# A change to a kernel

A Trainium2 kernel in raw Bass. Each change is traced through the code before it is run; then its result is given, and at the end why.

## The inputs

From the reference program:

~~~python
kernel_name = 'mk_hybrid_d1_jaxref_r8_4f3e2b'
~~~

The reference program's inputs, by name, type and shape:

~~~text
L0_attn_a_x: float32 [2, 1024, 128]
L0_attn_a_Wq1: float32 [128, 128]
L0_attn_a_Wq2: float32 [128, 128]
L0_attn_a_Wk1: float32 [128, 128]
L0_attn_a_Wk2: float32 [128, 128]
L0_attn_a_Wv: float32 [128, 256]
L0_attn_a_Wc: float32 [256, 128]
L0_attn_a_lq1: float32 [16, 8]
L0_attn_a_lk1: float32 [16, 8]
L0_attn_a_lq2: float32 [16, 8]
L0_attn_a_lk2: float32 [16, 8]
L0_attn_b_Wq: float32 [128, 1024]
L0_attn_b_Wk: float32 [128, 1024]
L0_attn_b_Wv: float32 [128, 1024]
L0_attn_b_Wo: float32 [1024, 128]
L0_attn_b_Wa: float32 [128, 16]
L0_attn_b_ba: float32 [16]
L0_ffn_router_w: float32 [8, 128]
L0_ffn_w_gate: float32 [8, 128, 512]
L0_ffn_w_up: float32 [8, 128, 512]
L0_ffn_w_down: float32 [8, 512, 128]
~~~

## The kernel

This version passes the check below. Parts that the changes do not touch are left out, as marked.

~~~python
import math
from contextlib import ExitStack
import concourse.bass as bass
from concourse import mybir
F32 = mybir.dt.float32
BF16 = mybir.dt.bfloat16
U32 = mybir.dt.uint32
ALU = mybir.AluOpType
ACT = mybir.ActivationFunctionType
AX = mybir.AxisListType
P = 128
LAMBDA_INIT = 0.8 - 0.6 * math.exp(-0.3 * (2 - 1))
# ... lines 13 to 17 left out
class Chain:
    def __init__(self, eng, sem, base=0):
        self.eng, self.sem, self.n, self.base = eng, sem, 0, base
    def link(self, ins):
        self.n += 1
        ins.then_inc(self.sem, 1)
        self.eng.wait_ge(self.sem, self.base + self.n)
def from_(t, lo):
    return not isinstance(t, int) or t >= lo
def over_pairs(eng, lo, hi, body, width=2):
    for s in range(lo, hi):
        body(s, s % width)
def layer_norm(nc, tag, X, XN, XNT, ident, NT, x_loaded=None, on_pool=None, on_pe=None, on_sync=None,
               tp=None, on_dve=None):
    with ExitStack() as ctx:
# ... lines 33 to 39 left out
        dve_step = nc.alloc_semaphore(f"{tag}_dve_step")
        var_ready = nc.alloc_semaphore(f"{tag}_var_ready")
        sd_ready = nc.alloc_semaphore(f"{tag}_sd_ready")
        xn_ready = nc.alloc_semaphore(f"{tag}_xn_ready")
        tp_ready = nc.alloc_semaphore(f"{tag}_tp_ready")
        tp_free = nc.alloc_semaphore(f"{tag}_tp_free")
        block = ctx.enter_context(nc.Block())
        if on_pool is not None:
            @block.gpsimd
            def _(pool):
                on_pool()
        if on_sync is not None:
            @block.sync
            def _(sp):
                on_sync(sp)
        @block.vector
        def _(dve):
            chain = Chain(dve, dve_step)
            if on_dve is not None:
                on_dve()
            for t in range(NT):
                if x_loaded is not None and t % 4 == 0:
                    dve.wait_ge(x_loaded[t // 4], 16)
                last = nc.vector.bn_stats(stats[:, t, :], X[:, t, :])
            chain.link(last)
            for t in range(NT):
                last = nc.vector.bn_aggr(mv[:, t, :], stats[:, t, :])
            chain.link(last)
            nc.vector.tensor_scalar_add(ve[:], mv[:, :, 1], LN_EPS).then_inc(var_ready, 1)
            dve.wait_ge(sd_ready, 1)
            chain.link(nc.vector.reciprocal(rstd[:], sd[:]))
            for t in range(NT):
                nc.vector.tensor_scalar(XN[:, t, :], X[:, t, :], mv[:, t, 0:1], rstd[:, t:t + 1],
                                        ALU.subtract, ALU.mult).then_inc(xn_ready, 1)
        @block.scalar
        def _(act):
            act.wait_ge(var_ready, 1)
            nc.scalar.activation(sd[:], ve[:], ACT.Sqrt).then_inc(sd_ready, 1)
            for q in range(NT // 4):
                act.wait_ge(tp_ready, q + 1)
                nc.scalar.activation(XNT[:, q * 512:(q + 1) * 512], tp[:, q % 2, :], ACT.Copy).then_inc(tp_free, 1)
        @block.tensor
        def _(pe):
            for t in range(NT):
                q = t // 4
                if t % 4 == 0 and q >= 2:
                    pe.wait_ge(tp_free, q - 1)
                pe.wait_ge(xn_ready, t + 1)
                last = nc.tensor.transpose(tp[:, q % 2, (t % 4) * P:(t % 4 + 1) * P], XN[:, t, :], ident[:])
                if t % 4 == 3:
                    last.then_inc(tp_ready, 1)
                if on_pe is not None and t % 4 == 3 and q:
                    pe.wait_ge(tp_free, q)
                    for j in range(4 * q - 4, 4 * q):
                        on_pe(j)
            if on_pe is not None:
                pe.wait_ge(tp_free, NT // 4)
                for j in range(NT - 4, NT):
                    on_pe(j)
def diff_attention(nc, X, W3, ident, identb, io, scratch, load_next):
    NB, NTOK, D, H, HS = 2, 1024, 128, 16, 8
    NT = NB * NTOK // P
# ... lines 102 to 111 left out
    with ExitStack() as ctx:
        def sb(name, shape, dt=F32):
            return ctx.enter_context(nc.sbuf_tensor(name, shape, dt))
        def sem(name):
            return nc.alloc_semaphore(name)
# ... lines 117 to 122 left out
        turned_over = nc.alloc_semaphore("a_turned_over")
        QS, KS = (W3[:, i * half:(i + 1) * half].bitcast(BF16).rearrange("p (s h n) -> p s h n", s=NQ, h=2)
                  for i in range(2))
        g_loaded = [nc.alloc_semaphore(f"g_loaded{i}") for i in range(NQ)]
        parts_stored = [nc.alloc_semaphore(f"a_parts_stored{b}") for b in range(NB)]
# ... lines 128 to 138 left out
        with ExitStack() as c2:
# ... lines 140 to 142 left out
            w_turned = nc.alloc_semaphore("a_w_turned")
# ... lines 144 to 148 left out
            w_loaded = nc.alloc_semaphore("a_w_loaded")
            x_loaded = [nc.alloc_semaphore(f"a_x_loaded{i}") for i in range(4)]
# ... lines 151 to 156 left out
            with ExitStack() as c3:
                XN = c3.enter_context(nc.sbuf_tensor("a_XN", [P, NT, D], F32))
                vpad = nc.alloc_semaphore("a_vpad")
                rows_set = nc.alloc_semaphore("a_rows_set")
                mask_zero = nc.alloc_semaphore("a_mask_zero")
                def load_inputs(sp):
                    xv = io["x"].rearrange("b (t p) d -> p (b t) d", p=P)
                    for c in range(4):
                        sp.dma_start(X[:, 4 * c:4 * c + 4, :], xv[:, 4 * c:4 * c + 4, :]).then_inc(x_loaded[c], 16)
# ... lines 166 to 170 left out
                def fill_rows():
                    nc.gpsimd.memset(maskb[:], 0.0).then_inc(mask_zero, 1)
                    nc.gpsimd.wait_ge(mask_zero, 1)
                    nc.gpsimd.affine_select(out=maskb[:], in_=maskb[:], compare_op=ALU.is_ge, fill=NEG, base=0,
                                            pattern=[[0, 4], [-1, P]], channel_multiplier=1).then_inc(rows_set, 1)
# ... lines 176 to 182 left out
            def s2(name):
                return nc.alloc_semaphore(name)
# ... lines 185 to 189 left out
            with nc.Block() as block:
                @block.tensor
                def _(pe):
                    pe.wait_ge(w_loaded, 16 * 9)
                    pe.wait_ge(w_turned, 1)
                    for n, (att, qk, b, c) in enumerate(items):
                        if n >= 3:
                            pe.wait_ge(rest_ready, n - 2)
                        nc.tensor.matmul(pp[:, n % 3, :], WP[:, 2 * att + qk, :],
                                         XNT[:, b * NTOK + c * 512:b * NTOK + c * 512 + 512],
                                         start=True, stop=True).then_inc(qk_ready, 1)
                        t = n
                        if t >= 2:
                            pe.wait_ge(v_free, t - 1)
                        nc.tensor.matmul(pv[:, t % 2, 0:2 * P], XNT[:, t * P:(t + 1) * P], WV[:],
                                         start=True, stop=True).then_inc(v_ready, 1)
                @block.scalar
                def _(act):
                    act.wait_ge(lsum_ready, 1)
                    nc.scalar.activation(le[:], ls[:], ACT.Exp).then_inc(lexp_ready, 1)
                    for n in range(len(items) + 1):
                        if n < len(items):
                            act.wait_ge(qk_ready, n + 1)
                            nc.scalar.activation(part_of(n, 0), pp[:, n % 3, :], ACT.Copy).then_inc(p0_ready, 1)
                        if n:
                            act.wait_ge(rest_ready, n)
                            nc.scalar.activation(part_of(n - 1, 1), rest[:, (n - 1) % 3, :], ACT.Copy)\
                              .then_inc(p1_ready, 1)
                @block.vector
                def _(dve):
# ... lines 220 to 225 left out
                    nc.vector.reduce_sum(ls[:], lp[:], AX.X).then_inc(lsum_ready, 1)
# ... lines 227 to 229 left out
                    for n in range(len(items)):
# ... lines 231 to 233 left out
                        nc.vector.tensor_tensor(rest[:, n % 3, :], pp[:, n % 3, :], part_of(n, 0),
                                                ALU.subtract).then_inc(rest_ready, 1)
# ... lines 236 to 244 left out
                def _(pool):
                    for n in range(len(items)):
                        pool.wait_ge(p1_ready, n + 1)
                        nc.gpsimd.tensor_tensor(part_of(n, 2), rest[:, n % 3, :], part_of(n, 1),
                                                ALU.subtract).then_inc(p2_ready, 1)
                @block.sync
                def _(sp):
                    sp.wait_ge(rows_set, 1)
                    for dst, src in ((identx, identb), (maskx, maskb)):
                        for base in HALF:
                            sp.dma_start(dst[64 - base:128 - base], src[base:base + 64]).then_inc(turned_over, 16)
                    for n, (att, qk, b, c) in enumerate(items):
                        if c == 0:
                            continue
                        sp.wait_ge(p2_ready, n + 1)
                        for part in range(3):
                            dst = QK[qk, part, :, b * 8:(b + 1) * 8, :, att, :]
                            sp.dma_start(dst.rearrange("d g h n -> d (g h) n"), parts[:, n // 2, part])\
                              .then_inc(parts_stored[b], 16)
                        if n == len(items) // 2 + 3:
                            sp.wait_ge(parts_stored[0], NSTORED)
                            load_operands(sp, 0, 0)
        with ExitStack() as c2:
            def s2(name):
                return nc.alloc_semaphore(name)
# ... lines 270 to 324 left out
            with nc.Block() as block:
                @block.sync
                def _(sp):
                    sp.wait_ge(const_s, 1)
                    def m_store(g):
                        sp.wait_ge(s1_free, slot_of["turn", g, 0] + 1)
                        for a, base in enumerate(HALF):
                            for t in range(2):
                                sp.dma_start(QS[base + KR + t:base + KR + t + 1, g % NQ]
                                             .rearrange("o h (k q) -> o (h k) q", q=P),
                                             mrow[2 * KB * a:2 * KB * (a + 1), t]).then_inc(m_rows, 16)
                    load_operands(sp, 1, 1)
                    load_operands(sp, 2, 2)
                    sp.wait_ge(parts_stored[1], NSTORED)
                    m_store(0)
                    for g in range(1, G):
                        m_store(g)
                        if g + 2 < G:
                            sp.wait_ge(s2_done, g * N2 * U)
                            load_operands(sp, g + 2, (g + 2) % NQ)
# ... lines 345 to 448 left out
                def _(act):
                    for b in range(NB):
                        act.wait_ge(parts_stored[b], NSTORED)
                    def sums_out(g, c):
                        act.wait_ge(pv_done, g * N2 + (N2 if c else END0 + 1))
                        nc.scalar.activation(OT[:, g, c * 512:(c + 1) * 512], PV[:], ACT.Copy).then_inc(pv_free, 1)
                    for n in range(G * N2):
                        g, i = divmod(n, N2)
                        for u in range(U):
                            j = n * U + u
                            act.wait_ge(s2_done, j + 1)
                            if n >= 4 and u == 0:
                                act.wait_ge(pv_done, n - 3 + (1 if (n - 4) % N2 == 2 else 0))
                            nc.scalar.activation(PB[:, j % NPB, :], S2[:, j % 3, :], ACT.Exp, scale=SC).then_inc(exp_done, 1)
                        if i == END0 + VALUE_LAG:
                            sums_out(g, 0)
                        if i == VALUE_LAG - 1 and g:
                            sums_out(g - 1, 1)
                    sums_out(G - 1, 1)
                @block.gpsimd
                def _(pool):
                    for g in range(G):
                        for i, k in masked:
                            n = g * N2 + i
                            pool.wait_ge(exp_done, (n + 1) * U)
                            first, col = n * U % NPB, t2[i][k][3]
                            tri = PB[:, first:first + U, col:col + P]
                            nc.gpsimd.affine_select(out=tri, in_=tri, compare_op=ALU.is_ge, fill=0.0, base=0,
                                                    pattern=[[0, U], [1, P]], channel_multiplier=-1).then_inc(mask_done, 1)
# ... lines 478 to 522 left out
        with ExitStack() as c2:
            def sb2(name, shape, dt=F32):
                return c2.enter_context(nc.sbuf_tensor(name, shape, dt))
            def s2(name):
                return nc.alloc_semaphore(name)
# ... lines 528 to 543 left out
            with nc.Block() as block:
                @block.sync
                def _(sp):
                    sp.dma_start(WC[:], io["Wc"].rearrange("(k p) n -> p k n", p=P)).then_inc(wc_loaded, 16)
                    load_next(sp)
# ... lines 549 to 582 left out
                def _(act):
                    for k in range(NP + 4):
                        _, p1, p2, _, p4, _ = stages(k)
                        if p2 is not None:
                            act.wait_ge(var_ready, p2 + 1)
                            nc.scalar.activation(sd[:, p2 % NB2], var[:, p2 % NB2], ACT.Sqrt).then_inc(sd_ready, 1)
                        if p4 is not None:
                            act.wait_ge(yt_done, p4 + 1)
                            nc.scalar.activation(ynT[:], YT[:], ACT.Copy).then_inc(ynt_ready, 1)
                        if p1 is not None:
                            act.wait_ge(yc_ready, p1 + 1)
                            nc.scalar.activation(sq[:, p1 % NB2], yc[:, p1 % NB2], ACT.Square).then_inc(sq_ready, 1)
                @block.gpsimd
                def _(pool):
                    def over_values(ap):
                        return ap.unsqueeze(3).to_broadcast([P, 16, 2, 16])
                    for k in range(NP + 3):
# ... lines 600 to 612 left out
                        if p0 is not None:
                            b = p0 % NB2
                            pool.wait_ge(tp_free, 2 * p0 + 2)
                            nc.gpsimd.tensor_tensor(y1[:, b], y1[:, b], y2[:, b], ALU.subtract).then_inc(y_ready, 1)
                @block.vector
                def _(dve):
                    chain = Chain(dve, c_step)
                    lam_b = lam[:].rearrange("p (k h) -> p k h", h=2)
                    def divide(pr):
                        for t in range(2):
# ... lines 623 to 625 left out
                            chain.link(nc.vector.tensor_tensor(rd[:, q, :, 1], rd[:, q, :, 1], lam_b, ALU.mult))
                            for a, y in ((0, y1), (1, y2)):
                                last = nc.vector.tensor_tensor(
                                    y[:, b, q], TP[:, q, :, a, 0:16],
                                    rd[:, q, :, a].unsqueeze(3).to_broadcast([P, 8, 2, 16]), ALU.mult)
                            last.then_inc(tp_free, 1)
                    for k in range(NP + 5):
                        p0, p1, p2, p3, _, p5 = stages(k)
                        if p3 is not None:
# ... lines 635 to 637 left out
                            nc.vector.tensor_scalar(rs[:, b], rs[:, b], 1.0 - LAMBDA_INIT, None, ALU.mult)\
                              .then_inc(rs_ready, 1)
                        if p2 is not None:
                            b = p2 % NB2
                            dve.wait_ge(sq_ready, p2 + 1)
                            chain.link(nc.vector.reduce_sum(var[:, b], sq[:, b], AX.X))
                            nc.vector.tensor_scalar(var[:, b], var[:, b], 1.0 / 16, LN_EPS, ALU.mult, ALU.add)\
                              .then_inc(var_ready, 1)
                        if p1 is not None:
                            b = p1 % NB2
                            dve.wait_ge(y_ready, p1 + 1)
                            chain.link(nc.vector.reduce_sum(mean[:, b], y1[:, b], AX.X))
                            nc.vector.tensor_scalar(mean[:, b], mean[:, b], 1.0 / 16, None, ALU.mult)\
                              .then_inc(mean_ready, 1)
                        if p0 is not None:
                            divide(p0)
                        if p5 is not None:
                            dve.wait_ge(oc_done, p5 + 1)
                            xs = X[:, 2 * p5:2 * p5 + 2, :].rearrange("p t d -> p (t d)")
                            nc.vector.tensor_tensor(xs, xs, OC[:, 0:2 * P], ALU.add).then_inc(x_added, 1)
class Router:
    E, TOPK, FF = 8, 2, 512
    NT = 16
    SLOTS = NT * TOPK + E - 1
def load_experts(nc, sp, W3, io, loaded):
    E, FF = Router.E, Router.FF
# ... lines 664 to 669 left out
def moe(nc, tag, X, W3, ident, io, scratch, experts_loaded, prefetch, store=None):
    E, FF, NT, SLOTS = Router.E, Router.FF, Router.NT, Router.SLOTS
    FK = FF // P
    NTOK, ROWS = NT * P, 2 * NT * P
    XD, YD = scratch["xn"], scratch["yd"]
# ... lines 675 to 677 left out
    with ExitStack() as ctx:
        def sb(name, shape, dt=F32):
            return ctx.enter_context(nc.sbuf_tensor(f"{tag}_{name}", shape, dt))
        def sem(name):
            return nc.alloc_semaphore(f"{tag}_{name}")
        wts = sb("wts", [P, 2, NT])
        source = sb("source", [P, SLOTS], U32)
        target = sb("target", [P, SLOTS], U32)
        etab = sb("etab", [1, SLOTS], U32)
        with ExitStack() as c2:
            def sb2(name, shape, dt=F32):
                return c2.enter_context(nc.sbuf_tensor(f"{tag}_{name}", shape, dt))
            def s2(name):
                return nc.alloc_semaphore(f"{tag}_{name}")
# ... lines 692 to 698 left out
            ios = sb2("ios", [1, SLOTS])
# ... lines 700 to 709 left out
            sover = sb2("sover", [1, SLOTS, E])
            sef = sb2("sef", [1, SLOTS])
            iol = sb2("iol", [P, P], BF16)
            iop = sb2("iop", [P, 1])
            spare = sb2("spare", [P, SLOTS])
            pair = sb2("pair", [P, 2 * NT])
            iosl = sb2("iosl", [P, SLOTS])
            slot_oh = sb2("slot_oh", [P, 2 * NT, SLOTS])
            place_oh = sb2("place_oh", [P, 2 * NT, P], BF16)
# ... lines 719 to 725 stand in the diff
            rw_loaded, const_r, r_step, lg_done, z_ready, ex_ready, m_ready, rc_done, xn_stored, slotted, marked, placed, iv_done = map(
                s2, ("rw_loaded", "const_r", "r_step", "lg_done", "z_ready", "ex_ready", "m_ready", "rc_done", "xn_stored",
                     "slotted", "marked", "placed", "iv_done"))
            def constants():
                nc.gpsimd.iota(ioe[:], [[1, E]], base=0, channel_multiplier=0,
                               allow_small_or_imprecise_dtypes=True).then_inc(const_r, 1)
                nc.gpsimd.iota(iot[:], [[P, NT]], base=0, channel_multiplier=0,
                               allow_small_or_imprecise_dtypes=True).then_inc(const_r, 1)
                nc.gpsimd.iota(ios[:], [[1, SLOTS]], base=0, channel_multiplier=0,
                               allow_small_or_imprecise_dtypes=True).then_inc(const_r, 1)
                nc.gpsimd.iota(iosl[:], [[1, SLOTS]], base=0, channel_multiplier=0,
                               allow_small_or_imprecise_dtypes=True).then_inc(const_r, 1)
                nc.gpsimd.iota(iol[:], [[1, P]], base=0, channel_multiplier=0,
# ... lines 739 to 745 stand in the diff
                nc.gpsimd.memset(ones[:], 1.0).then_inc(const_r, 1)
                nc.gpsimd.memset(tri[:], 1.0).then_inc(const_r, 1)
                nc.gpsimd.wait_ge(const_r, 10)
                nc.gpsimd.affine_select(out=tri[:], in_=tri[:], compare_op=ALU.is_gt, fill=0.0, base=0,
                                        pattern=[[1, P]], channel_multiplier=-1).then_inc(const_r, 1)
            def load_router(sp):
                with nc.allow_non_contiguous_dma("router weights, 4 KiB"):
                    sp.dma_start(RW[:], io["router_w"].rearrange("e d -> d e")).then_inc(rw_loaded, 16)
# ... lines 754 to 760 left out
            layer_norm(nc, tag + "_ln", X, XN, XNT, ident, NT, None, constants, logits, load_router)
            with nc.Block() as block:
                @block.sync
                def _(sp):
                    sp.dma_start(XD[:, :].rearrange("(t p) d -> p t d", p=P), XN[:]).then_inc(xn_stored, 16)
                    sp.wait_ge(xn_stored, 16)
                @block.tensor
                def _(pe):
                    pe.wait_ge(const_r, 11)
                    pe.wait_ge(m_ready, 1)
                    Mf = M[:].rearrange("p t e -> p (t e)")
                    nc.tensor.matmul(RC[:, 0].rearrange("p t e -> p (t e)"), tri[:], Mf, start=True, stop=True)
                    nc.tensor.matmul(RC[:, 1].rearrange("p t e -> p (t e)"), ones[:], Mf, start=True, stop=True)\
                      .then_inc(rc_done, 1)
                    pe.wait_ge(marked, 2)
                    for i in range(2 * NT):
                        if i % 8 == 0:
                            pe.wait_ge(placed, i // 8 + 1)
                        last = nc.tensor.matmul(IV[:, 0:2 * SLOTS], place_oh[:, i], marks[:, i].rearrange("p a s -> p (a s)"),
                                                start=(i == 0), stop=(i == 2 * NT - 1))
                    last.then_inc(iv_done, 1)
                @block.scalar
                def _(act):
                    act.wait_ge(z_ready, 1)
                    nc.scalar.activation(ex[:], z[:], ACT.Exp).then_inc(ex_ready, 1)
                    act.wait_ge(slotted, 1)
                    nc.scalar.activation(marks[:, :, 1], slot_oh[:], ACT.Copy, scale=iop[:, 0:1]).then_inc(marked, 1)
                @block.vector
                def _(dve):
# ... lines 790 to 794 left out
                    chain.link(nc.vector.reduce_max(lmax[:], lg, AX.X))
                    nc.vector.tensor_tensor(z[:], lg, per_tile(lmax[:]), ALU.subtract).then_inc(z_ready, 1)
                    dve.wait_ge(ex_ready, 1)
                    chain.link(nc.vector.reduce_sum(lsum[:], ex[:], AX.X))
                    chain.link(nc.vector.reciprocal(lrec[:], lsum[:]))
                    chain.link(nc.vector.tensor_tensor(prob[:], ex[:], per_tile(lrec[:]), ALU.mult))
# ... lines 801 to 805 left out
                    nc.vector.tensor_tensor(wsum[:], top[:, :, 0], top[:, :, 1], ALU.add)
# ... lines 807 to 809 left out
                    for k in range(2):
                        nc.vector.tensor_tensor(wts[:, k], top[:, :, k], wrec[:], ALU.mult)
                    dve.wait_ge(const_r, 11)
                    for k in range(2):
                        last = nc.vector.tensor_tensor(OH[:, k], ioe[:].unsqueeze(1).to_broadcast([P, NT, E]),
                                                       per_tile(tidf[:, k]), ALU.is_equal)
                    chain.link(last)
                    nc.vector.tensor_tensor(M[:], OH[:, 0], OH[:, 1], ALU.add).then_inc(m_ready, 1)
                    dve.wait_ge(rc_done, 1)
                    chain.link(nc.vector.tensor_copy(cnt[:], RC[:, 1]))
                    for e in range(E):
                        last = nc.vector.tensor_tensor_scan(out=cinc[:, :, e], data0=ones[:, 0:NT], data1=cnt[:, :, e],
                                                            initial=0.0, op0=ALU.mult, op1=ALU.add)
# ... lines 823 to 825 left out
                    chain.link(nc.vector.reduce_sum(tiles[:], over[:], AX.X))
                    chain.link(nc.vector.tensor_tensor_scan(out=ends[:], data0=ones[:, 0:E], data1=tiles[:], initial=0.0,
                                                            op0=ALU.mult, op1=ALU.add))
                    chain.link(nc.vector.tensor_tensor(base[:], ends[:], tiles[:], ALU.subtract))
                    chain.link(nc.vector.tensor_scalar(base[:], base[:], float(P), None, ALU.mult))
                    chain.link(nc.vector.tensor_tensor(pos[:], cinc[:], cnt[:], ALU.subtract))
                    chain.link(nc.vector.tensor_tensor(pos[:], pos[:], RC[:, 0], ALU.add))
                    chain.link(nc.vector.tensor_tensor(pos[:], pos[:], base[:].unsqueeze(1).to_broadcast([P, NT, E]), ALU.add))
                    for k in range(2):
                        last = nc.vector.tensor_tensor(sel[:, k], pos[:], OH[:, k], ALU.mult)
                    chain.link(last)
                    chain.link(nc.vector.reduce_sum(posf[:], sel[:], AX.X))
# ... lines 838 to 842 left out
                    nc.vector.tensor_tensor(slot_oh[:], iosl[:].unsqueeze(1).to_broadcast([P, 2 * NT, SLOTS]),
                                            slotf[:].unsqueeze(2).to_broadcast([P, 2 * NT, SLOTS]), ALU.is_equal)\
                      .then_inc(slotted, 1)
                    dve.wait_ge(slotted, 1)
                    nc.vector.tensor_tensor(marks[:, :, 0], slot_oh[:], pair[:].unsqueeze(2)
                                            .to_broadcast([P, 2 * NT, SLOTS]), ALU.mult).then_inc(marked, 1)
                    for i in range(2 * NT):
                        ins = nc.vector.tensor_scalar(place_oh[:, i], iol[:], place[:, i:i + 1], None, ALU.is_equal)
                        if i % 8 == 7:
                            ins.then_inc(placed, 1)
                    chain.link(nc.vector.tensor_tensor(sover[:], ios[:].unsqueeze(2).to_broadcast([1, SLOTS, E]),
                                                       ends[0:1, :].unsqueeze(1).to_broadcast([1, SLOTS, E]), ALU.is_ge))
                    chain.link(nc.vector.reduce_sum(sef[:], sover[:], AX.X))
# ... lines 856 to 871 stand in the diff
            def sb2(name, shape, dt=F32):
                return c2.enter_context(nc.sbuf_tensor(f"{tag}_{name}", shape, dt))
            def s2(name):
                return nc.alloc_semaphore(f"{tag}_{name}")
            xs = sb2("xs", [P, XB, P])
            xt = sb2("xt", [P, 2, P])
# ... lines 878 to 883 stand in the diff
            UP = c2.enter_context(nc.psum_tensor(f"{tag}_UP", [P, 2, FF], F32))
            YP = c2.enter_context(nc.psum_tensor(f"{tag}_YP", [P, 512], F32))
            xs_loaded = [s2(f"xs_loaded{i}") for i in range(XB)]
# ... lines 887 to 893 stand in the diff
                        if s >= XB:
                            pool.wait_ge(xt_done, s - XB + 1)
                        pool.indirect_dma_start(out=xs[:, s % XB], out_offset=None, in_=XD[:, :],
                                                in_offset=bass.IndirectOffsetOnAxis(ap=source[:, s:s + 1], axis=0))\
                            .then_inc(xs_loaded[s % XB], 16)
                    def scatter(s):
                        pool.wait_ge(y_copied, s + 1)
                        pool.indirect_dma_start(out=YD[:, :], out_offset=bass.IndirectOffsetOnAxis(
                            ap=target[:, s:s + 1], axis=0), in_=ys[:, s % 2], in_offset=None)\
                            .then_inc(ys_stored[s % 2], 16)
                    for s in range(XB):
                        gather(s)
                    for s in range(SLOTS):
# ... lines 907 to 914 stand in the diff
                        pe.wait_ge(xs_loaded[s % XB], s // XB * 16 + 16)
                        if s:
                            pe.wait_ge(xt_copied, s)
                        nc.tensor.transpose(XT[:, 0:P], xs[:, s % XB], ident[:]).then_inc(xt_done, 1)
                    def expert(s):
                        return pe.value_load(etab[0:1, s:s + 1], min_val=0, max_val=E - 1)
                    def up(s):
                        pe.wait_ge(w_copied, s + 1)
# ... lines 923 to 941 left out
                    for s in range(SLOTS):
                        e = expert(s)
                        if s + 1 < SLOTS:
                            up(s + 1)
                        if s + 2 < SLOTS:
# ... lines 947 to 949 left out
                def _(act):
                    def x_copy(s, b):
                        act.wait_ge(xt_done, s + 1)
                        nc.scalar.activation(xt[:, b], XT[:, 0:P], ACT.Copy).then_inc(xt_copied, 1)
# ... lines 954 to 956 left out
                    def w_copy(s):
# ... lines 958 to 960 left out
                        nc.scalar.activation(wgu[:, s % 2], W3[:, 0:2 * n].rearrange("p (k e f) -> p k e f", k=2, e=E)
                                             [:, :, bass.ds(e, 1), :].rearrange("p k o f -> p k (o f)"), ACT.Copy)\
                          .then_inc(w_copied, 1)
                    act.wait_ge(experts_loaded, 48)
                    w_copy(0)
                    x_copy(0, 0)
                    w_copy(1)
                    for s in range(SLOTS):
                        if s + 1 < SLOTS:
                            x_copy(s + 1, (s + 1) % 2)
# ... lines 971 to 976 stand in the diff
                        dve.wait_ge(silu_done, s + 1)
                        dve.wait_ge(u_done, s + 1)
                        nc.vector.tensor_tensor(hs[:, b], gs[:, b], UP[:, b], ALU.mult).then_inc(h_ready, 1)
                    def y_copy(s, b):
                        dve.wait_ge(y_done, s + 1)
                        if not isinstance(s, int) or s >= 2:
                            dve.wait_ge(ys_stored[b], (s - b) * 8)
                        nc.vector.tensor_copy(ys[:, b], YP[:, 0:P]).then_inc(y_copied, 1)
                    for s in range(SLOTS):
                        gate(s, s % 2)
# ... lines 987 to 1030 stand in the diff
    VW = DH + 1
    EPS, SHIFT = 1e-6, 2.0
    with ExitStack() as ctx:
        def sb(name, shape, dt=F32):
            return ctx.enter_context(nc.sbuf_tensor("d_" + name, shape, dt))
        def sem(name):
            return nc.alloc_semaphore("d_" + name)
        XNT = sb("XNT", [P, NT * P])
# ... lines 1039 to 1068 left out
        def psum(name, shape):
            return ctx.enter_context(nc.psum_tensor("d_" + name, shape, F32))
# ... lines 1071 to 1077 left out
        (xc_ready, proj_done, elu_done, v_done, exp_done, yt_done, yt_copied, kt_done,
         kt_copied, lb_done, at_done, expd_done, neg_done, w_done, inter_done, intra_done,
         ox_ready, comb_done, rd_step, rd_ready, yn_done, wo_done, x_added, su_done, ks_done,
         sd_done, supd_done, masked) = map(sem, names)
        ZP, LP, TP = LB[:].rearrange("p h n -> p (h n)"), OI, OX
        LTP = (AT[0:3 * H].rearrange("p h n -> p (h n)"), SU[0:3 * H, :])
        (const_d, z_done, step_d, mz_ready, ez_ready, ez1_ready, lz_ready, la_ready, l_done, rem_ready, l_ready, e_ready,
         lp_ready, lt_done, lt_copied, nl_ready, nlc_ready, cut_ready) = map(
# ... lines 1086 to 1088 left out
        def constants():
# ... lines 1090 to 1093 left out
            nc.gpsimd.affine_select(out=triu[:], in_=triu[:], compare_op=ALU.is_ge, fill=0.0, base=0,
                                    pattern=[[1, P]], channel_multiplier=-1).then_inc(const_d, 1)
            for part in range(3):
                if part:
                    nc.gpsimd.wait_ge(const_d, 4 + part)
                nc.gpsimd.affine_select(out=pick1[:], in_=pick1[:], compare_op=ALU.not_equal, fill=1.0,
                                        base=-H * part, pattern=[[-1, H]],
                                        channel_multiplier=1).then_inc(const_d, 1)
# ... lines 1102 to 1114 left out
        layer_norm(nc, "d_ln", X, XN, XNT, ident, NT, None, constants, decay_logits, None, PA)
        with nc.Block() as block:
# ... lines 1117 to 1283 left out
            def _(act):
                def exp_(n, k, j):
# ... lines 1286 to 1288 left out
                    nc.scalar.activation(enegs[:, k], PA[:, j % 2], ACT.Relu, scale=-1.0).then_inc(neg_done, 1)
                    act.wait_ge(neg_done, n * 4 + (k + 1))
                    nc.scalar.activation(etmp[:, k], enegs[:, k], ACT.Exp, scale=-1.0).then_inc(exp_done, 1)
                def v_copy(n, b, c):
# ... lines 1293 to 1296 left out
                    nc.scalar.activation(V1[:, b, 8 * c:8 * c + 8, 0:DH], PA[:, c].rearrange("p (h v) -> p h v", v=DH),
                                         ACT.Copy).then_inc(v_done, 1)
# ... lines 1299 to 1306 left out
                def yt_copy(t, c):
# ... lines 1308 to 1310 left out
                    nc.scalar.activation(YTS[:, 4 * c:4 * c + 4], TR[:], ACT.Copy).then_inc(yt_copied, 1)
# ... lines 1312 to 1372 left out
            def _(pool):
# ... lines 1374 to 1380 left out
                def mask(t, i):
                    pool.wait_ge(expd_done, t * 4 + (i + 1))
                    nc.gpsimd.tensor_tensor(gate_d[:, i:i + 1], ident[:, 0:1], ident[:, 0:1], ALU.add)
                    nc.gpsimd.affine_select(out=DM[:, i % 2], in_=DM[:, i % 2], compare_op=ALU.is_ge, fill=0.0, base=0,
                                            pattern=[[0, 4], [1, P]], channel_multiplier=-1).then_inc(masked, 1)
                def keys_decayed(t, b):
# ... lines 1387 to 1389 left out
                    nc.gpsimd.tensor_tensor(KS[:, b].rearrange("p (h v) -> p h v", v=DH),
                                            Kn[:, b].rearrange("p (h v) -> p h v", v=DH),
                                            wk[:, bass.ds(t, 1), :].rearrange("p o h -> p (o h)").unsqueeze(2)
                                            .to_broadcast([P, H, DH]), ALU.mult).then_inc(ks_done, 1)
                def state_decayed(t, c):
# ... lines 1395 to 1397 left out
                    nc.gpsimd.tensor_tensor(SD[:, q].rearrange("p k h v -> p k (h v)"),
                                            S[:, q].rearrange("p k h v -> p k (h v)"),
                                            dec[:, bass.ds(t, 1), q].rearrange("p o h -> p (o h)").unsqueeze(2)
                                            .to_broadcast([P, 4, 2 * VW]), ALU.mult).then_inc(sd_done, 1)
                def divide(t, b):
# ... lines 1403 to 1405 left out
                    nc.gpsimd.tensor_tensor(YN[:].rearrange("p (h v) -> p h v", v=DH), O[:, b, :, 0:DH],
                                            rd[:].unsqueeze(2).to_broadcast([P, H, DH]), ALU.mult).then_inc(yn_done, 1)
# ... lines 1408 to 1439 left out
            def _(dve):
                def elu(n, k, j, dst):
                    dve.wait_ge(exp_done, n * 4 + (k + 1))
                    nc.vector.scalar_tensor_tensor(out=dst, in0=PA[:, j % 2], scalar=0.0, in1=etmp[:, k], op0=ALU.max,
                                                   op1=ALU.add).then_inc(elu_done, 1)
# ... lines 1445 to 1455 left out
                def weigh(t, i):
# ... lines 1457 to 1460 left out
                    nc.vector.tensor_tensor(WB[:, i % 2], AT[:], DM[:, i % 2], ALU.mult).then_inc(w_done, 1)
                def combine(t, b, i):
# ... lines 1463 to 1465 left out
                    nc.vector.tensor_tensor(ox[:], OX[:, 0:4 * VW].rearrange("p (h v) -> p h v", v=VW),
                                            eL[:, bass.ds(t, 1), 4 * i:4 * i + 4].rearrange("p o h -> p (o h)")
                                            .unsqueeze(2).to_broadcast([P, 4, VW]), ALU.mult).then_inc(ox_ready, 1)
                    dve.wait_ge(ox_ready, t * 4 + (i + 1))
                    nc.vector.tensor_tensor(O[:, b, 4 * i:4 * i + 4].rearrange("p h v -> p (h v)"), OI[:, 0:4 * VW],
                                            ox[:].rearrange("p h v -> p (h v)"), ALU.add).then_inc(comb_done, 1)
# ... lines 1472 to 1488 left out
                def add_out(t):
                    dve.wait_ge(wo_done, t + 1)
                    xs = X[:, bass.ds(t, 1), :].rearrange("p o d -> p (o d)")
                    nc.vector.tensor_tensor(xs, xs, SU[:, 0:D], ALU.add).then_inc(x_added, 1)
# ... lines 1493 to 1523 left out
                nc.vector.scalar_tensor_tensor(out=la[:], in0=zz[:], scalar=0.0, in1=lz[:], op0=ALU.min,
                                               op1=ALU.subtract).then_inc(la_ready, 1)
# ... lines 1526 to 1528 left out
                nc.vector.tensor_tensor(rem[:].rearrange("p t h -> p (t h)"), TP[:, 0:NT * H],
                                        L[:].rearrange("p t h -> p (t h)"), ALU.subtract).then_inc(rem_ready, 1)
# ... lines 1531 to 1535 left out
                nc.vector.tensor_tensor(Lp[:, :, 2], Lr[:], Lp[:, :, 1], ALU.subtract).then_inc(lp_ready, 1)
# ... lines 1537 to 1548 left out
def program(nc, io, out, upto="all"):
    NT = 16
    with ExitStack() as ctx:
        X = ctx.enter_context(nc.sbuf_tensor("X", [P, NT, P], F32))
# ... lines 1553 to 1558 left out
        scratch = {"qk": nc.dram_tensor("qk_parts", [2, 3, 8, 16, 2, 2, 1024], BF16, kind="Internal"),
                   "xn": nc.dram_tensor("xn_rows", [NT * P, P], F32, kind="Internal"),
                   "yd": nc.dram_tensor("yd_rows", [2 * NT * P + Router.SLOTS * P, P], F32, kind="Internal")}
        with nc.Block() as block:
            @block.gpsimd
            def _(pool):
                nc.gpsimd.memset(ident[:], 0.0).then_inc(ident_zero, 1)
                nc.gpsimd.memset(identb[:], 0.0).then_inc(ident_zero, 1)
                pool.wait_ge(ident_zero, 2)
                for m in (ident, identb):
                    nc.gpsimd.affine_select(out=m[:], in_=m[:], compare_op=ALU.not_equal, fill=1.0, base=0,
                                            pattern=[[-1, P]], channel_multiplier=1).then_inc(ident_zero, 1)
# ... lines 1571 to 1602 left out
            def _(sp):
                sp.wait_ge(out_stored, 16 * 4)
# ... lines 1605 to 1622 left out
~~~

## The check

Each version is built for the chip and then run in the instruction-level simulator with its race detector on. The run must end, and the outputs must be finite and agree with the reference within bounds. A version can fail by a data race, a semaphore race, a deadlock, NaN or inf, wrong values, a read of memory that it has not written, or a refusal by the build. The simulator fills memory that was never written with NaN and refuses most reads of bytes that still belong to an earlier tile. The race detector takes semaphore waits and drains, with what follows from them, as order. Queue order serves between TensorE's matmuls and transposes, except in the row-tile case below; on another engine it does not order a compute instruction's write after an earlier compute instruction's read, whatever the distance. It also counts as data races, when nothing orders them, two engines on one PSUM bank and 32-partition quadrant, reads included; two matmuls from different row tiles of one tiling mode into one bank and quadrant; and two Pool instructions in which different Q7 cores both read or both write the same 16 partitions, the cores being counted from each operand's start partition. A wait on an engine's compute instruction covers its earlier compute instructions. Most reads of SBUF or PSUM bytes last written under another tensor's name are refused, padding included.

## Change 1, to the kernel above

~~~diff
--- before.py
+++ after.py
@@ -719,7 +719,9 @@
             marks = sb2("marks", [P, 2 * NT, 2, SLOTS], BF16)
             posi, sloti, placei = (sb2(k, [P, 2 * NT], U32) for k in ("posi", "sloti", "placei"))
             slotf, place = (sb2(k, [P, 2 * NT]) for k in ("slotf", "place"))
-            A, B, second, empty, token = (sb2(k, [P, SLOTS]) for k in ("A", "B", "second", "empty", "token"))
+            A, B, second, empty, token, tile_no = (
+                sb2(k, [P, SLOTS]) for k in ("A", "B", "second", "empty", "token", "tile_no"))
+            sourced = s2("sourced")
             IV = c2.enter_context(nc.psum_tensor(f"{tag}_IV", [P, 512], F32))
             LG = c2.enter_context(nc.psum_tensor(f"{tag}_LG", [P, 512], F32))
             RC = c2.enter_context(nc.psum_tensor(f"{tag}_RC", [P, 4, NT, E], F32))
@@ -739,7 +741,7 @@
                                allow_small_or_imprecise_dtypes=True).then_inc(const_r, 1)
                 nc.gpsimd.iota(iop[:], [[0, 1]], base=0, channel_multiplier=1,
                                allow_small_or_imprecise_dtypes=True).then_inc(const_r, 1)
-                nc.gpsimd.iota(spare[:], [[P, SLOTS]], base=ROWS + P, channel_multiplier=1,
+                nc.gpsimd.iota(spare[:], [[P, SLOTS]], base=ROWS + 1, channel_multiplier=1,
                                allow_small_or_imprecise_dtypes=True).then_inc(const_r, 1)
                 nc.gpsimd.iota(pair[:], [[1, 2 * NT]], base=1, channel_multiplier=0,
                                allow_small_or_imprecise_dtypes=True).then_inc(const_r, 1)
@@ -856,16 +858,18 @@
                     nc.vector.tensor_scalar(etab[:], sef[:], float(E - 1), None, ALU.min)
                     dve.wait_ge(iv_done, 1)
                     nc.vector.tensor_copy(A[:], IV[:, 0:SLOTS])
-                    chain.link(nc.vector.tensor_scalar_add(B[:], IV[:, SLOTS:2 * SLOTS], -float(P)))
-                    nc.vector.tensor_scalar(second[:], A[:], float(NT + 1), -float(NT), ALU.is_ge, ALU.mult)
-                    chain.link(nc.vector.scalar_tensor_tensor(out=empty[:], in0=A[:], scalar=0.0, in1=spare[:], op0=ALU.is_equal,
-                                                              op1=ALU.mult))
-                    chain.link(nc.vector.tensor_tensor(second[:], second[:], A[:], ALU.add))
-                    nc.vector.scalar_tensor_tensor(out=token[:], in0=second[:], scalar=float(P), in1=B[:], op0=ALU.mult,
+                    chain.link(nc.vector.tensor_scalar(B[:], IV[:, SLOTS:2 * SLOTS], float(P), None, ALU.subtract))
+                    chain.link(nc.vector.tensor_scalar(second[:], A[:], float(NT + 1), -float(NT), ALU.is_ge, ALU.mult))
+                    chain.link(nc.vector.tensor_tensor(tile_no[:], second[:], A[:], ALU.add))
+                    nc.vector.scalar_tensor_tensor(out=token[:], in0=tile_no[:], scalar=float(P), in1=B[:], op0=ALU.mult,
                                                    op1=ALU.add)
-                    chain.link(nc.vector.scalar_tensor_tensor(out=B[:], in0=A[:], scalar=float(P), in1=B[:], op0=ALU.mult,
-                                                              op1=ALU.add))
-                    nc.vector.tensor_scalar(source[:], token[:], 0.0, None, ALU.max)
+                    chain.link(nc.vector.scalar_tensor_tensor(out=empty[:], in0=A[:], scalar=0.0, in1=spare[:],
+                                                              op0=ALU.is_equal, op1=ALU.mult))
+                    nc.vector.tensor_scalar(source[:], token[:], 0.0, None, ALU.max).then_inc(sourced, 1)
+                    chain.link(nc.vector.tensor_scalar(B[:], IV[:, SLOTS:2 * SLOTS], float(NT), -1.0, ALU.mult, ALU.add))
+                    chain.link(nc.vector.scalar_tensor_tensor(out=B[:], in0=second[:], scalar=-float(NTOK // NT), in1=B[:],
+                                                              op0=ALU.mult, op1=ALU.add))
+                    chain.link(nc.vector.tensor_tensor(B[:], B[:], tile_no[:], ALU.add))
                     nc.vector.tensor_tensor(target[:], B[:], empty[:], ALU.add)
         XB = 4
         with ExitStack() as c2:
@@ -878,6 +882,9 @@
             gs = sb2("gs", [P, 2, FF])
             hs = sb2("hs", [P, 2, FF])
             ys = sb2("ys", [P, 2, P])
+            GB = sb2("GB", [P, 4, 2, 4, P])
+            gathered = [[s2(f"gathered{q}{k}") for k in range(2)] for q in range(4)]
+            weighted, first_added, summed = s2("weighted"), s2("first_added"), s2("summed")
             wgu = sb2("wgu", [P, 2, 2, FF])
             XT = c2.enter_context(nc.psum_tensor(f"{tag}_XT", [P, 512], F32))
             GP = c2.enter_context(nc.psum_tensor(f"{tag}_GP", [P, 2, FF], F32))
@@ -887,7 +894,20 @@
             ys_stored = [s2(f"ys_stored{i}") for i in range(2)]
             w_copied, xt_done, xt_copied, g_done, u_done, silu_done, h_ready, y_done, y_copied = map(
                 s2, ("w_copied", "xt_done", "xt_copied", "g_done", "u_done", "silu_done", "h_ready", "y_done", "y_copied"))
+            def results_in(eng, k):
+                eng.wait_ge(ys_stored[0], 16 * ((SLOTS + 1) // 2))
+                eng.wait_ge(ys_stored[1], 16 * (SLOTS // 2))
+                rows = YD[k * NTOK:(k + 1) * NTOK, :].rearrange("(p t) d -> p t d", t=NT)
+                for q in range(4):
+                    eng.dma_start(GB[:, q, k], rows[:, 4 * q:4 * q + 4, :]).then_inc(gathered[q][k], 16)
             with nc.Block() as block:
+                @block.sync
+                def _(sp):
+                    results_in(sp, 0)
+                    if store is not None:
+                        for q in range(4):
+                            sp.wait_ge(summed, q + 1)
+                            store(sp, q)
                 @block.gpsimd
                 def _(pool):
                     def gather(s):
@@ -907,8 +927,11 @@
                         if s + XB < SLOTS:
                             gather(s + XB)
                         scatter(s)
-                    pool.wait_ge(ys_stored[0], 16 * ((SLOTS + 1) // 2))
-                    pool.wait_ge(ys_stored[1], 16 * (SLOTS // 2))
+                    for q in range(3):
+                        pool.wait_ge(weighted, 4 * q + 4)
+                        pool.wait_ge(first_added, q + 1)
+                        nc.gpsimd.tensor_tensor(X[:, 4 * q:4 * q + 4, :], X[:, 4 * q:4 * q + 4, :], GB[:, q, 1], ALU.add)\
+                          .then_inc(summed, 1)
                 @block.tensor
                 def _(pe):
                     def x_turn(s):
@@ -971,6 +994,13 @@
                         silu(s, s % 2)
                         if s + 2 < SLOTS:
                             w_copy(s + 2)
+                    results_in(act, 1)
+                    for t in range(NT):
+                        q = t // 4
+                        if t % 4 == 0:
+                            act.wait_ge(gathered[q][1], 16)
+                        nc.scalar.activation(GB[:, q, 1, t % 4], GB[:, q, 1, t % 4], ACT.Copy, scale=wts[:, 1, t:t + 1])\
+                          .then_inc(weighted, 1)
                 @block.vector
                 def _(dve):
                     def gate(s, b):
@@ -987,44 +1017,18 @@
                         if s:
                             y_copy(s - 1, (s - 1) % 2)
                     y_copy(SLOTS - 1, (SLOTS - 1) % 2)
-        with ExitStack() as c2:
-            GB = c2.enter_context(nc.sbuf_tensor(f"{tag}_GB", [P, NT, 2, P], F32))
-            gathered = [nc.alloc_semaphore(f"{tag}_gathered{i}") for i in range(4)]
-            weighted = nc.alloc_semaphore(f"{tag}_weighted")
-            summed = nc.alloc_semaphore(f"{tag}_summed")
-            added = nc.alloc_semaphore(f"{tag}_added")
-            with nc.Block() as block:
-                @block.sync
-                def _(sp):
-                    for q in range(4):
-                        for k in range(2):
-                            rows = slice(k * NTOK + q * 4 * P, k * NTOK + (q + 1) * 4 * P)
-                            sp.dma_start(GB[:, 4 * q:4 * q + 4, k], YD[rows, :].rearrange("(t p) d -> p t d", p=P))\
-                              .then_inc(gathered[q], 16)
-                    if store is not None:
-                        for q in range(4):
-                            sp.wait_ge(summed, 4 * q + 4)
-                            store(sp, q)
-                @block.scalar
-                def _(act):
                     for t in range(NT):
+                        q = t // 4
                         if t % 4 == 0:
-                            act.wait_ge(gathered[t // 4], 16 * 2)
-                        nc.scalar.activation(GB[:, t, 0, :], GB[:, t, 0, :], ACT.Copy, scale=wts[:, 0, t:t + 1])\
-                          .then_inc(weighted, 1)
-                @block.gpsimd
-                def _(pool):
-                    for q in range(4):
-                        pool.wait_ge(weighted, 4 * q + 4)
-                        nc.gpsimd.tensor_tensor(X[:, 4 * q:4 * q + 4, :], X[:, 4 * q:4 * q + 4, :],
-                                                GB[:, 4 * q:4 * q + 4, 0, :], ALU.add).then_inc(added, 1)
-                @block.vector
-                def _(dve):
-                    for t in range(NT):
-                        if t % 4 == 0:
-                            dve.wait_ge(added, t // 4 + 1)
-                        nc.vector.scalar_tensor_tensor(out=X[:, t, :], in0=GB[:, t, 1, :], scalar=wts[:, 1, t:t + 1],
-                                                       in1=X[:, t, :], op0=ALU.mult, op1=ALU.add).then_inc(summed, 1)
+                            dve.wait_ge(gathered[q][0], 16)
+                        last = nc.vector.scalar_tensor_tensor(out=X[:, t, :], in0=GB[:, q, 0, t % 4],
+                                                              scalar=wts[:, 0, t:t + 1], in1=X[:, t, :], op0=ALU.mult,
+                                                              op1=ALU.add)
+                        if t % 4 == 3:
+                            last.then_inc(first_added, 1)
+                    dve.wait_ge(weighted, NT)
+                    dve.wait_ge(first_added, 4)
+                    nc.vector.tensor_tensor(X[:, 12:16, :], X[:, 12:16, :], GB[:, 3, 1], ALU.add).then_inc(summed, 1)
 def decay_attention(nc, X, ident, identb, weights):
     NT, CPS, D, H, DH = 16, 8, 128, 16, 64
     HP, HG = H // 2, 4
~~~

### Trace

1. The diff in order.
 - 719: adds SBUF `tile_no` [P, SLOTS] (39 fp32 = 156 B) and semaphore `sourced`.
 - 739: the base of `spare` goes from ROWS+P to ROWS+1.
 - 856: recomputes `B`, `second`, `token`, `empty`, `source` and `target`.
 - 878: moves `GB` into the expert scope as [P,4,2,4,P], with 8 `gathered` semaphores, `weighted`, `first_added` and `summed`.
 - 887: adds `results_in`, and a sync body that loads k=0 and stores.
 - 907: Pool's two `ys_stored` waits give way to three adds into X.
 - 971: ACT loads k=1 and scales it.
 - 987: the separate combine block goes, and DVE adds the k=0 terms and the last quarter.

2. Is the new `target` the row that the new reader expects? IV holds A = 16k+t+1 and the token's partition p, since `pair` starts at 1 and `iop` at 0.
 - For k=0, t=3, p=5: A=4, second=0, tile_no=4. Token = 4·128 + 5−128 = 389 = 3·128+5, which is right. B = 5·16−1 = 79, plus 0, plus 4 = 83 = 5·16+3.
 - For k=1, t=15, p=127: A=32, second=−16, tile_no=16. B = 2031 + (−128)(−16) = 2031+2048 = 4079, plus 16 = 4095. That is the last row of `(p t)` for k=1.
 - For an empty slot: A=0, so B = −1 and spare = ROWS+1+128s+q, giving ROWS+128s+q. At s=38, q=127 this is the last row of `yd_rows`. Token = −128 and `max` makes it 0.
 All values are integers far below 2^24, and every row 0..4095 is written once. The layouts agree.

3. `B` is read by `token` and then overwritten from IV. Can the write overtake the read? The `token` instruction carries no link, but the next one, `chain.link(... out=empty ...)`, does. A wait on an engine's compute instruction covers its earlier compute instructions, so `token` has finished before `source` reads it and before `B` is rewritten. `A` is covered in the same way by the first link on `B`. `second`, `tile_no` and both later forms of `B` are each linked before use. `sourced` has no waiter in the printed lines, which costs nothing. The second IV read still stands behind `iv_done`, after which PE writes IV no more.

4. Operands: the second IV read gives a VectorE instruction one PSUM input. `tensor_scalar` with `subtract`, and with `mult, add`, are ordinary forms. Pool's adds take X and `GB`, both in SBUF. `GB` is 4·2·4·128·4 = 16384 B per partition, now beside xs 2 KiB, xt 1, gs 4, hs 4, ys 1 and wgu 8. The size of W3 is not printed, so the full total cannot be formed. Semaphores grow by a net five per call (sourced, plus eight `gathered` for four). The total is not printed either.

5. Can `results_in` read YD too early? SLOTS = 39, so the waits are 16·20 = 320 and 16·19 = 304: twenty even and nineteen odd scatters. Those are the whole totals of each semaphore, so nothing partial meets them. SP and ACT both make both waits before loading. Each `gathered[q][k]` has one DMA and a wait for 16. The destination `GB[:, q, k]` is [128,4,128], matching `rows[:, 4q:4q+4, :]`.

6. Pool's removed waits on `ys_stored` are now made by SP and ACT in the same block. ACT reaches `results_in` after its last `silu`, and the scatters need only `y_copied` from DVE, which does not wait on that part of ACT. No cycle appears.

7. ACT, t=0: it waits for `gathered[0][1]`, scales `GB[:,0,1,0]` in place by `wts[:,1,0]`, and `weighted` becomes 1; after t=15 it is 16. DVE, t=0: it waits for `gathered[0][0]`, updates `X[:,0]`, and at t=3 `first_added` becomes 1; at t=15 it is 4. Pool, q=0: it waits for `weighted` ≥ 4 and `first_added` ≥ 1, then adds into X[:,0:4]. At q=2 it needs 12 and 3. DVE's last add covers X[:,12:16] behind `weighted` ≥ 16 and `first_added` ≥ 4. Every writer of X is ordered after the earlier writer of its quarter, and the weights match their k.

8. Who raises `summed`? Pool does so three times (q = 0, 1, 2), and DVE once, by `nc.vector.tensor_tensor(X[:, 12:16, :], ...).then_inc(summed, 1)`. SP runs `sp.wait_ge(summed, q + 1)` and then `store(sp, q)`. Does anything place DVE's increment after Pool's three? DVE waits on `weighted`, raised by ACT, and on `first_added`, raised by DVE itself. Neither depends on Pool. Pool in turn waits on nothing that follows DVE's last add. The two are concurrent.

9. Followed to a value: once `weighted` = 16 and `first_added` = 4, DVE may finish with Pool still on q=0. `summed` is then 1 from DVE, SP passes its wait for 1, and `store(sp, 0)` may read X[:,0:4] while Pool writes it. Likewise the wait for 3 can be met by two Pool increments plus DVE's, leaving q=2 unfinished. Only the wait for 4, the full total, is sound. The Trainium skill's architecture overview calls engines independent processors that synchronise only through semaphores, so the likely timing gives no order.

10. Does the store path run? It stands under `if store is not None`. The body of `store` and the call are left out. `program` ends with `sp.wait_ge(out_stored, 16 * 4)`, which fits four quarter stores. The removed code had one engine, DVE, raise `summed`, so this hazard is new. `marked`, also raised by two engines, is waited for only at its total of 2.

11. Weighing: addresses, chain links, gather waits and quarter ordering hold. The fault is `summed`, counted by two unordered engines and waited for at 1, 2 and 3. The wait itself is ambiguous before any store follows, so a semaphore race should be met first, with a data race on X as its consequence. The fault does not need an unlucky schedule if the detector judges by order. What remains uncertain is the unseen call that passes `store`.

Verdict before the run: it fails with a semaphore race (chance of passing: 7 in 100).

### Result

The version failed with a semaphore race.

~~~text
SemaphoreRace: DVE (I-21609) increments semaphore 134:m2_summed from 3 to 4 and is not ordered after SP (I-18074)'s wait for it >= 1, which can be met by Pool (I-18393) (incremented it to 1) and also by this update: on hardware the wait may pass after either.
~~~

## Trying a fix

Steps 8 and 9 found this fault: the message's DVE update of `m2_summed` from 3 to 4 is not ordered after SP's wait for 1 or Pool's increment to 1. The last quarter needs its own count; `first_added`, raised only by DVE, supplies it and leaves DVE independent of Pool.

~~~diff
--- before.py
+++ after.py
@@ -907,5 +907,8 @@
                     if store is not None:
                         for q in range(4):
-                            sp.wait_ge(summed, q + 1)
+                            if q < 3:
+                                sp.wait_ge(summed, q + 1)
+                            else:
+                                sp.wait_ge(first_added, 5)
                             store(sp, q)
                 @block.gpsimd
@@ -1029,5 +1032,5 @@
                     dve.wait_ge(weighted, NT)
                     dve.wait_ge(first_added, 4)
-                    nc.vector.tensor_tensor(X[:, 12:16, :], X[:, 12:16, :], GB[:, 3, 1], ALU.add).then_inc(summed, 1)
+                    nc.vector.tensor_tensor(X[:, 12:16, :], X[:, 12:16, :], GB[:, 3, 1], ALU.add).then_inc(first_added, 1)
 def decay_attention(nc, X, ident, identb, weights):
     NT, CPS, D, H, DH = 16, 8, 128, 16, 64
~~~

Pool alone now raises `summed`, to 3, and DVE alone raises `first_added`, to 5. Each wait then meets increments of one engine in order, and the fifth follows DVE's own wait for 4. Pool's waits for 1 to 3 keep their meaning, and no semaphore or memory is added. A fault hidden behind this one, in the left-out `store` or in the output values, is the remaining risk, and a small one. Chance of passing: 90 in 100.

The patched version passed the check.

The run confirms that nothing else in the version stops the check; the patched version was not run on a chip. The patch cures the fault, adds no order and gives up no overlap. "needs its own count" is too strong: `dve.wait_ge(summed, 3)` before DVE's last add would also order it, at the cost of its overlap with Pool's adds. "independent of Pool" holds for those adds alone: `results_in` waits for Pool's scatters.

## Why change 1 failed

The case turns on how a wait for at least a count is met: an increment that it did not count is safe if ordered after the wait, or after the increments that the wait counted. DVE's last increment was ordered after neither. The message shows the first half of this; the second follows from the code, where nothing that DVE waits for comes after any of Pool's adds.

A chip is exposed too: an early DVE increment would let a quarter's store go out before Pool's add. Before the change DVE alone raised `summed`, in program order.

The trace in hindsight. Steps 8 and 9 decide it, and both hold.

Two wordings are loose. Step 8's "Neither depends on Pool" holds only for Pool's adds: ACT raises `weighted` after its waits on `ys_stored`, which Pool's scatters raise. Step 3's "both later forms of `B`" are three later writes in the diff, each of them linked. Recounted, target rows 83 and 4095, scatter totals 320 and 304 from 39 slots, 16384 bytes for `GB` and a net growth of five semaphores agree with the code.

Step 10 left the `store` call open; the message settles it, since SP's wait exists under the name `m2_summed`. The patched version was built and passed, so step 4's open totals of SBUF and semaphores fit, and the addresses of step 2 gave right values. The data race on X in steps 9 and 11 was never reported by a run.

To carry over. When a combine step is split between two engines, check every semaphore that both raise: where each increment is 1, as here, a wait below the full total names no particular producer unless each increment that it does not count is ordered after that wait or after the increments that it counts.
